# A change to a kernel

A Trainium2 kernel in Tile for eight cores. Each change is traced through the code before it is run; then its result is given, and at the end why.

## The inputs

From the reference program:

~~~python
kernel_name = 'mk_adaln_ffn_d1_seqx_r8_f84b39'
~~~

The reference program's inputs, by name, type and shape, before any split over the cores:

~~~text
x: bfloat16 [16, 128, 256]
cond_1024: bfloat16 [16, 128]
L0_cond_W3: bfloat16 [128, 256]
L0_cond_b3: bfloat16 [256]
L0_cond_W2: bfloat16 [256, 256]
L0_cond_b2: bfloat16 [256]
L0_ffn_w1: bfloat16 [1024, 256]
L0_ffn_w2: bfloat16 [256, 1024]
~~~

## The kernel

This version passes the check below.

~~~python
from concourse import bass, mybir
from concourse.libnrt import PhysicalAddress, logical_to_physical_core_id
from concourse.replica_groups import get_dma_mask_from_physical
F32 = mybir.dt.float32
BF = mybir.dt.bfloat16
FP16 = mybir.dt.float16
ALU = mybir.AluOpType
ACT = mybir.ActivationFunctionType
AX = mybir.AxisListType
ENG = mybir.EngineType
EPS = 1e-5
MAGIC = 12582912.0
GROUPS = [list(range(8))]
SHARD = ("core_a", "core_b", "hbm")
def input_shard_spec():
    return {
        "x": (SHARD, None, None),
        "cond_1024": (SHARD, None),
        "L0_ffn_w1": (SHARD, None),
        "L0_ffn_w2": (None, SHARD),
    }
def kernel(tc, ins, outs):
    nc = tc.nc
    x, cond = ins["x"], ins["cond_1024"]
    W3, b3, W2, b2 = ins["L0_cond_W3"], ins["L0_cond_b3"], ins["L0_cond_W2"], ins["L0_cond_b2"]
    w1, w2 = ins["L0_ffn_w1"], ins["L0_ffn_w2"]
    out = outs[0]
    V, S, G, T, P = nc.vector, nc.scalar, nc.gpsimd, nc.tensor, nc.sync
    with (
        tc.tile_pool(name="sb", bufs=1) as sb,
        tc.tile_pool(name="ps", bufs=1, space=bass.MemoryType.PSUM) as ps,
    ):
        def sbt(shape, dt, name):
            return sb.tile(shape, dt, name=name)
        def bank(shape, dt, name, n):
            return ps.tile(shape, dt, name=name, tag=f"b{n}", bufs=1)
        recv1 = sbt([128, 8], F32, "recv1")
        recv2 = sbt([128, 8], F32, "recv2")
        w1T = [sbt([128, 8, 128], BF, f"w1T{n}") for n in range(2)]
        w2T = sbt([128, 8, 256], BF, "w2T")
        every = [sbt([128, 8, 256], BF, f"every{t}") for t in range(2)]
        ov = out[:, :, :].rearrange("(r t) p d -> t p r d", t=2)
        with (
            tc.manual_schedule(engines={ENG.PE, ENG.Activation, ENG.DVE, ENG.Pool, ENG.SP}),
            tc.collective(
                replica_groups=GROUPS,
                shared_outs=[recv1[:], recv2[:], w1T[0][:], w1T[1][:], w2T[:], every[0][:], every[1][:]],
                sems=11,
            ) as cc,
        ):
            s_m1, s_m2, s_a, s_b, s_w2, *s_o = cc.sems
            w1s = sbt([128, 256], BF, "w1s")
            w2s = sbt([128, 2, 128], BF, "w2s")
            xs = sbt([128, 2, 256], BF, "xs")
            w2c = sbt([128, 2, 256], BF, "w2c")
            w3 = sbt([128, 256], BF, "w3")
            cT = sbt([128, 2], BF, "cT")
            b3T = sbt([128, 2], BF, "b3T")
            b2r = sbt([1, 256], BF, "b2r")
            P.dma_start(out=w1s[:], in_=w1[:, :])
            P.dma_start(out=xs[:], in_=x[:, :, :].rearrange("t p d -> p t d"))
            P.dma_start(out=w3[:], in_=W3[:, :])
            P.dma_start(out=cT[:], in_=cond[:, :].rearrange("t p -> p t"))
            P.dma_start(out=b3T[:], in_=b3[:].rearrange("(k p) -> p k", p=128))
            P.dma_start(out=b2r[:], in_=b2[:].rearrange("(a b) -> a b", a=1))
            P.dma_start(out=w2c[:], in_=W2[:, :].rearrange("(k p) d -> p k d", p=128))
            P.dma_start(out=w2s[:], in_=w2[:, :].rearrange("(i p) h -> p i h", p=128))
            S.preload_act_table(ACT.Gelu_apprx_tanh)
            ident = sbt([128, 128], BF, "ident")
            G.memset(ident[:], 1.0)
            G.affine_select(out=ident[:], in_=ident[:], compare_op=ALU.is_equal, fill=0.0,
                            base=0, pattern=[[-1, 128]], channel_multiplier=1)
            ones = sbt([128, 128], BF, "ones")
            V.memset(ones[:], 1.0)
            onesN = sbt([128, 128], F32, "onesN")
            V.memset(onesN[:], 0.5 / 262144.0)
            floor = sbt([128, 8], F32, "floor")
            V.memset(floor[:, 0:7], -1.0)
            V.memset(floor[:, 7:8], 0.5 * EPS)
            m384 = sbt([128, 1], F32, "m384")
            V.memset(m384[:], -384.0)
            p128 = sbt([128, 1], F32, "p128")
            V.memset(p128[:], 128.0)
            p384 = sbt([128, 1], F32, "p384")
            V.memset(p384[:], 384.0)
            mm = sbt([128, 128], BF, "mm")
            V.tensor_scalar(mm[:], ident[:], 128.0, 1.0, ALU.mult, ALU.add)
            identh = sbt([128, 128], FP16, "identh")
            V.tensor_copy(identh[:], ident[:])
            dum = bank([128, 128], F32, "dum", 0)
            def warm(n):
                for _ in range(n):
                    T.matmul(dum[:], lhsT=ones[:], rhs=ones[:], start=True, stop=True)
            acc1 = sbt([128, 1], F32, "acc1")
            acc2 = sbt([128, 1], F32, "acc2")
            V.tensor_reduce(acc1[:], w1s[:], AX.X, ALU.add, apply_absolute_value=True)
            cc.remote_dma_broadcast_einops(recv1[:].rearrange("p (r f) -> p r f", f=1), acc1[:], remote_sem=s_m1, repeat="R p f -> S p R f")
            cc.wait_inc(s_m1, 16, acquire=[recv1[:]])
            pw1 = [bank([128, 2, 64], BF, f"pw1{n}", 1 + n) for n in range(2)]
            px = [bank([128, 2, 128], F32, f"px{k}", 3 + k) for k in range(2)]
            pq = bank([128, 4], F32, "pq", 5)
            warm(17)
            for n in range(2):
                for k in range(2):
                    T.transpose(pw1[n][:, k, :], w1s[n * 64:n * 64 + 64, k * 128:(k + 1) * 128],
                                ident[n * 64:n * 64 + 64, n * 64:n * 64 + 64])
            warm(5)
            for t in range(2):
                for k in range(2):
                    T.matmul(px[k][:, t, :], lhsT=xs[:, t, k * 128:(k + 1) * 128], rhs=mm[:], start=True, stop=True)
            for k in range(2):
                T.matmul(pq[:, 2 * k:2 * k + 2], lhsT=w3[:, k * 128:(k + 1) * 128], rhs=cT[:], start=True, stop=True)
            warm(4)
            qe = [sbt([128, 2], F32, f"qe{k}") for k in range(2)]
            for k in range(2):
                V.tensor_scalar(qe[k][:], pq[:, 2 * k:2 * k + 2], b3T[:, k:k + 1], 0.0, ALU.add, ALU.max)
            xq = sbt([128, 2, 2, 128], BF, "xq")
            for t in range(2):
                V.tensor_scalar(xq[:, t, 0, :], px[0][:, t, :], qe[0][:, t:t + 1], None, ALU.mult)
                S.activation(xq[:, t, 1, :], px[1][:, t, :], ACT.Copy, scale=qe[1][:, t:t + 1])
            p1 = bank([128, 16], F32, "p1", 7)
            T.matmul(p1[:, 0:8], lhsT=onesN[:], rhs=recv1[:], start=True, stop=True)
            th1 = sbt([128, 8], F32, "th1")
            h1w = th1[:, 7:8]
            r1w = sbt([128, 1], F32, "r1w")
            ta = sbt([128, 2, 64], BF, "ta")
            tq1 = sbt([128, 2, 64], BF, "tq1")
            wp = [sbt([128, 2, 64], BF, f"wp{n}") for n in range(2)]
            absw2 = sbt([128, 256], BF, "absw2")
            V.tensor_tensor_scan(th1[:], p1[:, 0:8], floor[:], 0.0, ALU.add, ALU.max)
            V.tensor_scalar(ta[:], pw1[0][:], -1.0, h1w, ALU.mult, ALU.is_gt)
            V.reciprocal(r1w[:], h1w)
            V.scalar_tensor_tensor(wp[0][:], pw1[0][:], h1w, ta[:], ALU.is_gt, ALU.subtract)
            S.activation(absw2[:], w2s[:].rearrange("p i h -> p (i h)"), ACT.Abs, accum_out=acc2[:])
            S.activation(tq1[:], pw1[1][:], ACT.Identity, scale=r1w[:], bias=p384[:])
            S.activation(wp[1][:], tq1[:], ACT.Sign, bias=m384[:])
            def bcast(dst, src, sem):
                cc.remote_dma_broadcast_einops(dst, src, remote_sem=sem, repeat="R p f -> S p R f")
            bcast(w1T[0][:], wp[0][:].rearrange("p k h -> p (k h)"), s_a)
            cc.wait_inc(s_a, 16, acquire=[w1T[0][:]])
            bcast(recv2[:].rearrange("p (r f) -> p r f", f=1), acc2[:], s_m2)
            cc.wait_inc(s_m2, 16, acquire=[recv2[:]])
            bcast(w1T[1][:], wp[1][:].rearrange("p k h -> p (k h)"), s_b)
            cc.wait_inc(s_b, 16, acquire=[w1T[1][:]])
            py = [bank([128, 256], F32, f"py{t}", 5 + t) for t in range(2)]
            pw2 = bank([128, 256], BF, "pw2", 2)
            m1 = [sbt([128, 1], F32, f"m1{t}") for t in range(2)]
            r1 = [sbt([128, 1], F32, f"r1{t}") for t in range(2)]
            sc1 = [sbt([128, 1], F32, f"sc1{t}") for t in range(2)]
            yb = [sbt([128, 256], BF, f"yb{t}") for t in range(2)]
            yqT = sbt([128, 2, 2, 128], BF, "yqT")
            for t in range(2):
                T.matmul(py[t][:], lhsT=ones[0:1, :], rhs=b2r[:], start=True, stop=False)
                for k in range(2):
                    T.matmul(py[t][:], lhsT=xq[:, t, k, :], rhs=w2c[:, k, :], start=False, stop=(k == 1))
            for i in range(2):
                T.transpose(pw2[:, i * 128:(i + 1) * 128], w2s[:, i, :], ident[:])
            warm(10)
            for t in range(2):
                V.tensor_reduce(m1[t][:], py[t][:], AX.X, ALU.max)
            for t in range(2):
                V.tensor_scalar(m1[t][:], m1[t][:], EPS, 1.0 / 127.0, ALU.max, ALU.mult)
            for t in range(2):
                V.reciprocal(r1[t][:], m1[t][:])
            S.activation(yb[0][:], py[0][:], ACT.Identity, scale=r1[0][:], bias=p128[:])
            V.tensor_scalar(yb[1][:], py[1][:], r1[1][:], 128.0, ALU.mult, ALU.add)
            pyT = [bank([128, 2, 128], BF, f"pyT{t}", 3 + t) for t in range(2)]
            for t in (1, 0):
                for k in range(2):
                    T.transpose(pyT[t][:, k, :], yb[t][:, k * 128:(k + 1) * 128], ident[:])
            for t in range(2):
                G.tensor_scalar(sc1[t][:], m1[t][:], h1w, 2.0, ALU.mult, ALU.mult)
                V.tensor_scalar(yqT[:, t, :, :], pyT[t][:], 128.0, 128.0, ALU.max, ALU.subtract)
            th2 = sbt([128, 8], F32, "th2")
            h2w = th2[:, 7:8]
            ta2 = sbt([128, 256], BF, "ta2")
            w2p = sbt([128, 256], BF, "w2p")
            T.matmul(p1[:, 8:16], lhsT=onesN[:], rhs=recv2[:], start=True, stop=True)
            V.tensor_tensor_scan(th2[:], p1[:, 8:16], floor[:], 0.0, ALU.add, ALU.max)
            V.tensor_scalar(ta2[:], pw2[:], -1.0, h2w, ALU.mult, ALU.is_gt)
            V.scalar_tensor_tensor(w2p[:], pw2[:], h2w, ta2[:], ALU.is_gt, ALU.subtract)
            bcast(w2T[:], w2p[:], s_w2)
            cc.wait_inc(s_w2, 16, acquire=[w2T[:]])
            g = [sbt([128, 8, 128], F32, f"g{t}") for t in range(2)]
            m2 = [[sbt([128, 1], F32, f"m2{t}{n}") for n in range(2)] for t in range(2)]
            m2e = [sbt([128, 1], F32, f"m2e{t}") for t in range(2)]
            s2 = [sbt([128, 1], F32, f"s2{t}") for t in range(2)]
            r2 = [sbt([128, 1], F32, f"r2{t}") for t in range(2)]
            sc2 = [sbt([128, 1], F32, f"sc2{t}") for t in range(2)]
            hq = [sbt([128, 8, 128], FP16, f"hq{t}") for t in range(2)]
            hqT = [sbt([128, 8, 128], BF, f"hqT{t}") for t in range(2)]
            phb = {(0, 0): 1, (0, 1): 5, (1, 0): 6, (1, 1): 7}
            ptb = [(3, 4), (1, 5)]
            pob = [2, 6]
            pT, po = {}, {}
            def ffn1(t, n):
                ph = bank([128, 8, 64], F32, f"ph{t}{n}", phb[t, n])
                for k in range(2):
                    T.matmul(ph[:], lhsT=yqT[:, t, k, :], rhs=w1T[n][:, :, k * 64:(k + 1) * 64], start=(k == 0), stop=(k == 1))
                S.activation(g[t][:, :, n * 64:(n + 1) * 64], ph[:], ACT.Gelu_apprx_tanh, scale=sc1[t][:])
            def hmax(t, n):
                V.tensor_reduce(m2[t][n][:], g[t][:, :, n * 64:(n + 1) * 64], AX.XY, ALU.max, apply_absolute_value=True)
            def hfloor(t):
                G.tensor_scalar(m2e[t][:], m2[t][0][:], EPS, 1.0 / 127.0, ALU.max, ALU.mult)
            def hscale(t):
                V.scalar_tensor_tensor(s2[t][:], m2[t][1][:], 1.0 / 127.0, m2e[t][:], ALU.mult, ALU.max)
                V.reciprocal(r2[t][:], s2[t][:])
            def oscale(t):
                G.tensor_scalar(sc2[t][:], s2[t][:], h2w, 2.0, ALU.mult, ALU.mult)
            def quant(e, t, a, b):
                e.tensor_scalar(hq[t][:, a:b, :], g[t][:, a:b, :], r2[t][:], 1536.0, ALU.mult, ALU.add)
            def quant_s(t, a, b):
                S.activation(hq[t][:, a:b, :], g[t][:, a:b, :], ACT.Copy, scale=r2[t][:], bias=1536.0)
            def tr(t, a, b):
                pT[t, a] = bank([128, 4, 128], FP16, f"pT{t}{a}", ptb[t][a // 4])
                for c in range(a, b):
                    T.transpose(pT[t, a][:, c - a, :], hq[t][:, c, :], identh[:])
            def ev(t, a, b):
                V.tensor_scalar(hqT[t][:, a:b, :], pT[t, a][:], 1536.0, None, ALU.subtract)
            def ev_s(t, a, b):
                S.activation(hqT[t][:, a:b, :], pT[t, a][:], ACT.Copy, bias=-1536.0)
            border = [[4, 5, 6, 7, 0, 1, 2, 3], [0, 1, 2, 3, 4, 5, 6, 7]]
            def mm2(t, a, b):
                if a == 0:
                    po[t] = bank([128, 256], F32, f"po{t}", pob[t])
                for i in range(a, b):
                    c = border[t][i]
                    T.matmul(po[t][:], lhsT=hqT[t][:, c, :], rhs=w2T[:, c, :], start=(i == 0), stop=(i == 7))
            def outp(t):
                V.scalar_tensor_tensor(every[t][:, 0, :], po[t][:], sc2[t][:], xs[:, t, :], ALU.mult, ALU.add)
            ffn1(0, 0)
            ffn1(0, 1)
            ffn1(1, 0)
            ffn1(1, 1)
            hmax(0, 0)
            hfloor(0)
            hmax(0, 1)
            hscale(0)
            quant(G, 0, 0, 4)
            quant_s(0, 4, 8)
            oscale(0)
            warm(14)
            tr(0, 4, 8)
            tr(0, 0, 4)
            hmax(1, 0)
            hfloor(1)
            hmax(1, 1)
            ev(0, 0, 4)
            hscale(1)
            quant(V, 1, 0, 5)
            quant(G, 1, 5, 8)
            oscale(1)
            ev_s(0, 4, 8)
            mm2(0, 0, 8)
            tr(1, 0, 4)
            tr(1, 4, 8)
            ev(1, 0, 4)
            outp(0)
            ev_s(1, 4, 8)
            mm2(1, 0, 8)
            outp(1)
            for arm in tc.SwitchCoreId([ENG.Pool, ENG.SP]):
                rank = arm.logical % 8
                base = arm.logical - rank
                root = logical_to_physical_core_id(base, arm.node_id_4)
                pa = PhysicalAddress.from_phys(root, node_id=arm.node_id_4)
                masks = [0] + [
                    get_dma_mask_from_physical(logical_to_physical_core_id(base + r, arm.node_id_4), root)
                    for r in range(1, 8)]
                incs = [bin(m).count("1") for m in masks]
                near = [r for r in range(1, 8) if incs[r] == 16]
                far = [r for r in range(1, 8) if incs[r] != 16]
                parts = [
                    (t, s_o[3 * t + i], rs)
                    for t in range(2)
                    for i, rs in enumerate((near[:2], near[2:] + far[:3], far[3:]))]
                def store(t, rs):
                    while rs:
                        n = 1
                        while n < len(rs) and rs[n] - rs[n - 1] == rs[1] - rs[0]:
                            n += 1
                        sl = slice(rs[0], rs[n - 1] + 1, rs[1] - rs[0] if n > 1 else 1)
                        P.dma_start(out=ov[t][:, sl, :], in_=every[t][:, sl, :])
                        rs = rs[n:]
                if rank == 0:
                    for t, sem, rs in parts:
                        cc.wait_inc(sem, sum(incs[r] for r in rs), acquire=[every[t][:, r, :] for r in rs])
                        store(t, sorted(rs + [0] if rs == near[:2] else rs))
                else:
                    for t in range(2):
                        sem = [p[1] for p in parts if p[0] == t and rank in p[2]][0]
                        cc.remote_dma(every[t][:, rank, :], every[t][:, 0, :], remote_sem=sem,
                                      pid=pa.pnc, routing_id=pa.rid, dma_engine_mask=masks[rank])
~~~

## The check

Each version is built for the chip and then run in the instruction-level simulator with its race detector on. The run must end, and the outputs must be finite and agree with the reference within bounds. A version can fail by a data race, a semaphore race, a deadlock, NaN or inf, wrong values, a read of memory that it has not written, or a refusal by the build. The simulator fills memory that was never written with NaN and refuses most reads of bytes that still belong to an earlier tile. Tile gives a tile its slot at its first write; tiles of one tag take their slots in the order in which the code first writes them, while other ready work may be reordered; a deadlock over slots is found when the kernel is built.

## Change 1, to the kernel above

~~~diff
--- before.py
+++ after.py
@@ -87,10 +87,10 @@
             V.tensor_scalar(mm[:], ident[:], 128.0, 1.0, ALU.mult, ALU.add)
             identh = sbt([128, 128], FP16, "identh")
             V.tensor_copy(identh[:], ident[:])
-            dum = bank([128, 128], F32, "dum", 0)
+            dum = bank([128, 128], F32, "dum", 6)
             def warm(n):
                 for _ in range(n):
-                    T.matmul(dum[:], lhsT=ones[:], rhs=ones[:], start=True, stop=True)
+                    T.matmul(dum[:, 0:128], lhsT=ones[:], rhs=ones[:], start=True, stop=True)
             acc1 = sbt([128, 1], F32, "acc1")
             acc2 = sbt([128, 1], F32, "acc2")
             V.tensor_reduce(acc1[:], w1s[:], AX.X, ALU.add, apply_absolute_value=True)
@@ -110,7 +110,9 @@
                     T.matmul(px[k][:, t, :], lhsT=xs[:, t, k * 128:(k + 1) * 128], rhs=mm[:], start=True, stop=True)
             for k in range(2):
                 T.matmul(pq[:, 2 * k:2 * k + 2], lhsT=w3[:, k * 128:(k + 1) * 128], rhs=cT[:], start=True, stop=True)
-            warm(4)
+            warm(5)
+            py0 = bank([128, 256], F32, "py0", 0)
+            T.matmul(py0[:], lhsT=ones[0:1, :], rhs=b2r[:], start=True, stop=False)
             qe = [sbt([128, 2], F32, f"qe{k}") for k in range(2)]
             for k in range(2):
                 V.tensor_scalar(qe[k][:], pq[:, 2 * k:2 * k + 2], b3T[:, k:k + 1], 0.0, ALU.add, ALU.max)
@@ -142,7 +144,7 @@
             cc.wait_inc(s_m2, 16, acquire=[recv2[:]])
             bcast(w1T[1][:], wp[1][:].rearrange("p k h -> p (k h)"), s_b)
             cc.wait_inc(s_b, 16, acquire=[w1T[1][:]])
-            py = [bank([128, 256], F32, f"py{t}", 5 + t) for t in range(2)]
+            py = [py0, bank([128, 256], F32, "py1", 6)]
             pw2 = bank([128, 256], BF, "pw2", 2)
             m1 = [sbt([128, 1], F32, f"m1{t}") for t in range(2)]
             r1 = [sbt([128, 1], F32, f"r1{t}") for t in range(2)]
@@ -150,11 +152,13 @@
             yb = [sbt([128, 256], BF, f"yb{t}") for t in range(2)]
             yqT = sbt([128, 2, 2, 128], BF, "yqT")
             for t in range(2):
-                T.matmul(py[t][:], lhsT=ones[0:1, :], rhs=b2r[:], start=True, stop=False)
+                if t == 1:
+                    T.matmul(py[t][:], lhsT=ones[0:1, :], rhs=b2r[:], start=True, stop=False)
                 for k in range(2):
                     T.matmul(py[t][:], lhsT=xq[:, t, k, :], rhs=w2c[:, k, :], start=False, stop=(k == 1))
             for i in range(2):
                 T.transpose(pw2[:, i * 128:(i + 1) * 128], w2s[:, i, :], ident[:])
+            dum = bank([128, 128], F32, "dum2", 5)
             warm(10)
             for t in range(2):
                 V.tensor_reduce(m1[t][:], py[t][:], AX.X, ALU.max)
@@ -239,6 +243,7 @@
             quant(G, 0, 0, 4)
             quant_s(0, 4, 8)
             oscale(0)
+            dum = bank([128, 128], F32, "dum3", 0)
             warm(14)
             tr(0, 4, 8)
             tr(0, 0, 4)
~~~

### Trace

1. The hunks in order:
   - Hunk 1: `dum` moves from tag `b0` to `b6`, and `warm` writes `dum[:, 0:128]`.
   - Hunk 2: `warm(4)` becomes `warm(5)`. A new tile `py0`, [128,256] F32 in `b0`, gets its bias matmul before `qe`.
   - Hunk 3: `py` becomes `[py0, py1]`, so py0 sits in bank 0 instead of 5, and py1 stays in 6.
   - Hunk 4: the bias matmul in the loop is issued only for t=1, and `dum` is rebound to `dum2` in `b5` before `warm(10)`.
   - Hunk 5: `dum` is rebound to `dum3` in `b0` before `warm(14)`.

   No semaphore, remote transfer or SBUF tile changes.

2. Does `warm` follow the rebinding? `warm` never assigns `dum`. It looks up the enclosing variable of `kernel` at call time, and the rebindings are in that same scope. `warm(17)`, the first `warm(5)` and the second `warm(5)` therefore write bank 6, `warm(10)` writes bank 5 and `warm(14)` writes bank 0. The slice 0:128 covers the whole 128-column tile, so each output is 128 x 4 = 512 bytes per partition, as before.

3. Tag `b6`, in order of first write: dum, py1, ph10, po1.
   - The last write to dum is the fifth matmul of `warm(5)`, issued before `py0`.
   - py1 is created later at `py = [py0, bank([128, 256], F32, "py1", 6)]` and first written by the t=1 bias matmul.
   - Is any `warm` called between that creation and the rebinding to dum2? Only the creation of `pw2`, `m1` to `yqT`, the py matmuls and the two pw2 transposes lie there. No stale access to dum follows its release.
   - dum is written only by PE and py1 first by PE, and the Trainium skill's page on TensorE says matmuls start and complete in program order.
   - ph10 then waits for the readers of py1, namely `V.tensor_reduce(m1[t][:], py[t][:]...)` and `V.tensor_scalar(yb[1][:], py[1][:]...)`. Both come before `ffn1(1, 0)` in code and need nothing from it.

4. Tag `b5`: pq, dum2, ph01, pT[1,4].
   - pq is written by two matmuls of two columns each and read by the two `qe` operations on V.
   - dum2 is first written in `warm(10)`, so PE must wait for both qe reads. That wait is generated from the slot release. Can it close a cycle? qe needs pq and `b3T`, and b3T is a plain input load. PE has already waited for xq, which is made from qe, for the py matmuls, so the wait is already met.
   - ph01 follows the tenth matmul of `warm(10)`, PE after PE. pT[1,4] (FP16, 4 x 128 x 2 = 1024 bytes) follows the gelu read of ph01, as before.

5. Tag `b0`: py0, dum3.
   - py0 has 256 x 4 = 1024 bytes, inside the 2 KiB bank.
   - Its readers are the max reduction of t=0 on V and `S.activation(yb[0][:], py[0][:]...)`.
   - dum3 is first written at `warm(14)`, after all four ffn1 calls. Those need yqT for both t, which needs yb[0] through pyT, so PE has already passed that chain. The wait for the V reduction is met the same way, since m1[0] feeds r1[0] and that feeds yb[0].
   - Nothing in `b0` comes after dum3, and no engine reads it. No tile from b0 is used after dum3 is created, because py[0] ends at yb[0].

6. Accumulation in py0.
   - The early matmul has `start=True, stop=False`: it clears bank 0's bits, overwrites 256 columns with b2r, and sets the bits on all four quadrants since M=128.
   - The later ones are `start=False, stop=(k == 1)` for k=0 and 1.
   - Does anything clear or write bank 0 between them? On PE there comes only `T.matmul(p1[:, 0:8], ...)`, in bank 7. The last `warm(5)` is before the bias matmul and in bank 6. pw2 lies in bank 2 and `warm(10)` in bank 5. The PSUM page scopes a clear to the bank of the output, so the p1 start in bank 7 leaves the open group whole. py0 ends as b2 + x·W2 over both k, the former sum in the former order.

7. py1: for t=1 the condition is true, so the bias matmul with `start=True` precedes its k=0 and k=1 matmuls. The stale warm-up numbers in bank 6 are overwritten in columns 0:256, and the bits are cleared. For t=0 the skipped bias is the one already issued. Each group gets its bias exactly once.

8. Operands of the moved matmul. `ones[0:1, :]` is [1,128] BF, written by `V.memset(ones[:], 1.0)` before any warm. `b2r` is [1,256] BF, written by the sixth load on P. Tile makes PE wait for that load.
   - Can this early wait hang? Loads on P wait for nothing that PE makes, and the later stores come after them. PE is merely held until the bias lands, and then goes to p1, which waits for recv1.
   - recv1 depends on acc1 and the remote broadcast, and neither needs PE.
   - The output has 256 columns, at most 512, and contraction 1 on both operands. The shape is legal.

9. Bank conflicts between engines, as the new schedule places them.
   - While py0's bias is written to bank 0, V reads pq in bank 5 and px0 in 3, and S reads px1 in 4.
   - While `warm(10)` writes bank 5, V reads py in banks 0 and 6. The old layout had py0 itself in bank 5, and the dum move avoids meeting it.
   - While `warm(14)` writes bank 0, S and V may still read ph tiles in 1, 5, 6 and 7.
   - Within one tile, Tile orders the PE writes of py0 before V and S read it, and V's reduction and S's read of py0 are joined through r1[0]. Bank 6 has V alone reading py1.

10. Row tiles: the K=1 bias matmul and the K=128 matmuls enter the same bank 0. The PSUM page warns of two writes from different row tiles in one bank at once. The bias matmul is now separated from the k matmuls by p1 and by the wait for xq. For py1 the K=1 matmul is followed by the K=128 one, whose array use covers the first's rows, so they are not disjoint row tiles side by side. dum's K=128 writes before py1 are of the full array as well.

11. Space: tags b0 to b7 remain eight, each padded to one bank, 8 x 2 KiB = 16 KiB. Each tile is at most 2 KiB. The tile names py0, py1, dum, dum2 and dum3 are distinct. SBUF does not grow.

12. Weighing. No fault was found on any schedule. The riskiest new access is the open accumulation group in bank 0. The forecast is that the run ends with unchanged values.

Verdict before the run: it passes the check (chance of passing: 95 in 100).

### Result

The version passed the check.

## Why change 1 passed

A near version deadlocked:

~~~text
concourse.bass_interp.DeadlockException: Deadlock detected!
Tile ph01_308 (needed by I-309, InstMatmult from kernel.py::203) is waiting for a slot of tag 'b5' of pool 'ps' (bufs=1); all of that tag's slots are held by dum2_248.
If the tiles on a line above must be live at the same time, raise bufs= for their tag or give some of them another tag.
Core 0, ins I-310, InstMatmult from kernel.py::203 deadlocked waiting for instruction I-309, InstMatmult from kernel.py::203 to start in instruction I-310
Core 0, ins I-311, InstActivation from kernel.py::204 deadlocked waiting for instruction I-310, InstMatmult from kernel.py::203 to complete in instruction I-311
[cut]
~~~

From that version to this one:

~~~diff
--- before.py
+++ after.py
@@ -244,4 +244,5 @@
             quant_s(0, 4, 8)
             oscale(0)
+            dum = bank([128, 128], F32, "dum3", 0)
             warm(14)
             tr(0, 4, 8)
~~~

The place that could most easily have broken is the reuse of tag `b5`. It has one slot, and after pq it serves `dum2`, then `ph01`, then the second pT tile of t=1. The schedule is manual and PE runs in code order. `warm` looks up `dum` when it is called, so the line `dum = bank([128, 128], F32, "dum3", 0)` sends `warm(14)` to bank 0. The last access to dum2 is then the tenth matmul of `warm(10)`, before `ffn1(0, 1)`, and the slot comes free for ph01.

The near version differs only in lacking that line. There `warm(14)` still writes dum2, so dum2 stays live past `ffn1(0, 1)`. The ph01 matmul needs the slot, while the writes that would end dum2's life stand behind it on PE. The message says this: ph01 waits for tag `b5`, "held by dum2_248". That a tile holds its slot until its last access comes from the message and the code.

Bank 0 is free for dum3. py0's readers are the t=0 max and `S.activation(yb[0][:], py[0][:]...)`. Both lie on the path to the t=0 half of yqT, which the two `ffn1(0, n)` calls need and which PE has therefore waited for before `warm(14)`.

The trace in hindsight. The forecast was right. Steps 4 and 5 decided it: step 4 ends dum2's use at "the tenth matmul of `warm(10)`", and step 5 shows bank 0 idle when dum3 is first written. The trace never says that dum2 would block ph01 without the dum3 line; step 12 ranks the open accumulation group in bank 0 as the main risk instead.

Step 9 is false in "S and V may still read ph tiles in 1, 5, 6 and 7": only `S.activation(g[t]...)` reads ph. V's `hmax` reads g, in SBUF.

The pass settles for the checker the doubts over slots, the early wait for b2r and the values. It settles nothing about step 10 on the chip, where the order of K=1 and K=128 writes is an inference.

To carry over. When a scratch PSUM tile reached through a helper moves to a shared one-slot tag under a manual schedule, list every later call of the helper. Check that the name is rebound before any call that follows the first write of the tag's next tile.
